# A change to a kernel

A Trainium2 kernel in Tile for eight cores. Each change is traced through the code before it is run; then its result is given, and at the end why.

## The inputs

From the reference program:

~~~python
kernel_name = 'mk_adj_resnorm_d2_adj_r2_7df60a'
~~~

The reference program's inputs, by name, type and shape, before any split over the cores:

~~~text
x: bfloat16 [16, 512, 256]
adj: bfloat16 [16, 512, 512]
L0_gnn_W1: bfloat16 [512, 256]
L0_gnn_b1: bfloat16 [512]
L0_gnn_gamma: bfloat16 [512]
L0_gnn_beta: bfloat16 [512]
L0_gnn_W2: bfloat16 [256, 512]
L0_gnn_b2: bfloat16 [256]
L1_gnn_Wv: bfloat16 [256, 256]
L1_gnn_bv: bfloat16 [256]
L1_gnn_aw: bfloat16 [512, 1]
L1_gnn_ab: bfloat16 [1]
L1_gnn_Wk: bfloat16 [3, 256, 256]
L1_gnn_bk: bfloat16 [3, 256]
~~~

## The kernel

This version passes the check below.

~~~python
import concourse.bass as bass
import concourse.tile as tile
from concourse import mybir
from concourse.masks import make_identity
BF = mybir.dt.bfloat16
F32 = mybir.dt.float32
ALU = mybir.AluOpType
ACTF = mybir.ActivationFunctionType
P = 128
C = 512
D = 256
DH = 512
EPS = 1e-5
LAG = 2
def input_shard_spec() -> dict[str, tuple]:
    return {
        "x": (("core_a", "core_b", "hbm"), None, None),
        "adj": (("core_a", "core_b", "hbm"), None, None),
    }
def kernel(tc: tile.TileContext, ins: dict, outs: list) -> None:
    nc = tc.nc
    out = outs[0][:]
    x, adj = ins["x"][:], ins["adj"][:]
    V, S, G, T = nc.vector, nc.scalar, nc.gpsimd, nc.tensor
    with (
        tc.sbuf_pool(name="const", bufs=1) as cst,
        tc.sbuf_pool(name="work", bufs=2) as wk,
        tc.sbuf_pool(name="small", bufs=2) as sml,
        tc.psum_pool(name="ps", bufs=8) as ps,
    ):
        def bank(name):
            return ps.tile([P, 512], F32, tag="bank", name=name)
        def bank2(name):
            return ps.tile([P, 512], F32, tag="bank", name=name).rearrange("p (b d) -> p b d", b=2)
        def bankT(name):
            return ps.tile([P, 2, C], BF, tag="bank", name=name)
        warm = cst.tile([P, 512], BF, name="warm")
        V.memset(warm[:], 0.0)
        ident = cst.tile([P, P], BF, name="ident")
        make_identity(nc, ident[:])
        ones = cst.tile([P, P], BF, name="ones")
        V.memset(ones[:], 1.0)
        inv = cst.tile([P, P], BF, name="inv")
        V.memset(inv[:], 1.0 / DH)
        nhalf = cst.tile([P, 4], F32, name="nhalf")
        V.memset(nhalf[:], -0.5)
        A, X = [], []
        for g in range(2):
            A.append(wk.tile([P, 4, C], BF, tag="A", name=f"A{g}"))
            X.append(wk.tile([P, 4, D], BF, tag="X", name=f"X{g}"))
        av = [adj[g].rearrange("(b p) e -> p b e", p=P) for g in range(2)]
        xv = [x[g].rearrange("(b p) e -> p b e", p=P) for g in range(2)]
        for h in range(2):
            eng = nc.sync if h == 0 else nc.scalar
            eng.dma_start(out=A[0][:, 2 * h : 2 * h + 2, :], in_=av[0][:, 2 * h : 2 * h + 2, :])
        nc.sync.dma_start(out=X[0][:], in_=xv[0])
        w1r = cst.tile([P, 4, D], BF, name="w1r")
        w2r = cst.tile([P, 2, DH], BF, name="w2r")
        nc.sync.dma_start(out=w1r[:], in_=ins["L0_gnn_W1"][:].rearrange("(b p) d -> p b d", p=P))
        nc.sync.dma_start(out=A[1][:], in_=av[1])
        vrow = cst.tile([12, P], BF, name="vrow")
        for i, nm in enumerate(("L0_gnn_b1", "L0_gnn_gamma", "L0_gnn_beta")):
            nc.gpsimd.dma_start(out=vrow[4 * i : 4 * i + 4, :], in_=ins[nm][:].rearrange("(b p) -> b p", p=P))
        nc.sync.dma_start(out=w2r[:], in_=ins["L0_gnn_W2"][:].rearrange("(b p) d -> p b d", p=P))
        nc.sync.dma_start(out=X[1][:], in_=xv[1])
        b2B = cst.tile([P, D], BF, name="b2B")
        nc.gpsimd.dma_start(out=b2B[:], in_=ins["L0_gnn_b2"][:].partition_broadcast(P))
        wkt = cst.tile([P, 3, 2, D], BF, name="wkt")
        for k in range(3):
            nc.sync.dma_start(out=wkt[:, k, :, :], in_=ins["L1_gnn_Wk"][k].rearrange("(b p) d -> p b d", p=P))
        wv = cst.tile([P, 2, D], BF, name="wv")
        nc.sync.dma_start(out=wv[:], in_=ins["L1_gnn_Wv"][:].rearrange("(b p) d -> p b d", p=P))
        awB = cst.tile([P, 2, D], BF, name="awB")
        nc.gpsimd.dma_start(
            out=awB[:], in_=ins["L1_gnn_aw"][:].rearrange("(k d) o -> k (d o)", k=2).partition_broadcast(P)
        )
        bvB = cst.tile([P, D], BF, name="bvB")
        nc.gpsimd.dma_start(out=bvB[:], in_=ins["L1_gnn_bv"][:].partition_broadcast(P))
        abB = cst.tile([P, 1], BF, name="abB")
        nc.gpsimd.dma_start(out=abB[:], in_=ins["L1_gnn_ab"][:].partition_broadcast(P))
        bk = cst.tile([3, D], BF, name="bk")
        nc.gpsimd.dma_start(out=bk[:], in_=ins["L1_gnn_bk"][:])
        pw = bank("pwarm")
        for i in range(8):
            T.matmul(pw[:], warm[:, 0:P], warm[:], start=True, stop=True)
        vcol = cst.tile([P, 12], F32, name="vcol")
        w1t = cst.tile([P, 2, DH], BF, name="w1t")
        wc = cst.tile([P, 4, D], BF, name="wc")
        wcm = cst.tile([P, 2, D], F32, name="wcm")
        def weights_a():
            pv = ps.tile([P, 12], BF, tag="bank", name="pv")
            T.transpose(pv[:], vrow[:], ident[:12, :12])
            V.tensor_copy(vcol[:], pv[:])
            p1 = ps.tile([P, 2, DH], BF, tag="bank", name="pw1")
            for db in range(2):
                for hb in range(4):
                    T.transpose(
                        p1[:, db, hb * P : (hb + 1) * P], w1r[:, hb, db * P : (db + 1) * P], ident[:]
                    )
            S.copy(w1t[:], p1[:])
        def weights_b():
            w2t = cst.tile([P, 4, D], BF, name="w2t")
            p2 = ps.tile([P, 4, D], BF, tag="bank", name="pw2")
            for hb in range(4):
                for ob in range(2):
                    T.transpose(
                        p2[:, hb, ob * P : (ob + 1) * P], w2r[:, ob, hb * P : (hb + 1) * P], ident[:]
                    )
            S.copy(w2t[:], p2[:])
            wg = cst.tile([P, 4, D], BF, name="wg")
            for hb in range(4):
                V.tensor_scalar(wg[:, hb, :], w2t[:, hb, :], vcol[:, 4 + hb : 5 + hb], None, ALU.mult)
            pm = bank2("pm")
            for hb in range(4):
                T.matmul(pm[:, 0, :], inv[:], wg[:, hb, :], start=hb == 0, stop=hb == 3)
            betaB = cst.tile([P, 4, P], BF, name="betaB")
            for hb in range(4):
                V.tensor_scalar(betaB[:, hb, :], ones[:], vcol[:, 8 + hb : 9 + hb], None, ALU.mult)
            for hb in range(4):
                T.matmul(pm[:, 1, :], betaB[:, hb, :], w2t[:, hb, :], start=hb == 0, stop=hb == 3)
            S.copy(wcm[:], pm[:])
            V.tensor_tensor(wc[:], wg[:], wcm[:, 0, :].unsqueeze(1).to_broadcast([P, 4, D]), ALU.subtract)
        vj = cst.tile([P, 2], BF, name="vj")
        viB = cst.tile([P, 2, P], BF, name="viB")
        cc = cst.tile([P, 1], F32, name="cc")
        def weights_c():
            vf = cst.tile([P, 2, 2], F32, name="vf")
            junk = cst.tile([P, D], BF, name="junk")
            for k in range(2):
                for db in range(2):
                    V.scalar_tensor_tensor(
                        junk[:], wv[:, db, :], 1.0, awB[:, k, :], ALU.mult, ALU.mult,
                        accum_out=vf[:, k, db : db + 1],
                    )
            V.tensor_copy(vj[:], vf[:, 0, :])
            for db in range(2):
                V.tensor_scalar(viB[:, db, :], ones[:], vf[:, 1, db : db + 1], None, ALU.mult)
            aws = cst.tile([P, D], F32, name="aws")
            V.tensor_tensor(aws[:], awB[:, 0, :], awB[:, 1, :], ALU.add)
            cc0 = cst.tile([P, 1], F32, name="cc0")
            V.scalar_tensor_tensor(junk[:], aws[:], 1.0, bvB[:], ALU.mult, ALU.mult, accum_out=cc0[:])
            V.tensor_tensor(cc[:], cc0[:], abB[:], ALU.add)
        every = cst.tile([P, 8, 2, 4, D], BF, name="every")
        NPC = 8
        def rstd_of(var_ap, name, n=4):
            ve = sml.tile([P, n], F32, name=name + "e")
            V.tensor_scalar(ve[:], var_ap, 0.0, EPS, ALU.max, ALU.add)
            r = sml.tile([P, n], F32, name=name + "r")
            G.tensor_tensor(r[:], ve[:], nhalf[:, 0:n], ALU.pow)
            return r
        def row_broadcast(col, name):
            dg = wk.tile([P, 4, P], BF, tag="dg", name=name + "dg")
            for cb in range(4):
                V.tensor_scalar(dg[:, cb, :], ident[:], col[:, cb : cb + 1], None, ALU.mult)
            pb = bank(name + "ps")
            T.matmul(pb[:], ones[:], dg[:].rearrange("p b c -> p (b c)"), start=True, stop=True)
            r = wk.tile([P, C], BF, tag="rb", name=name)
            S.copy(r[:], pb[:])
            return r
        def graph(g, send):
            a, xt = A[g], X[g]
            H = wk.tile([P, 4, C], BF, name="H")
            for h in range(2):
                V.tensor_scalar(H[:, 2 * h : 2 * h + 2, :], a[:, 2 * h : 2 * h + 2, :], 0.0, None, ALU.not_equal)
            AT = wk.tile([P, 4, C], BF, name="AT")
            for h in range(2):
                pt = bankT("pt")
                for e in range(2):
                    eb = 2 * h + e
                    for cb in range(4):
                        T.transpose(pt[:, e, cb * P : (cb + 1) * P], a[:, cb, eb * P : (eb + 1) * P], ident[:])
                S.copy(AT[:, 2 * h : 2 * h + 2, :], pt[:])
            x2 = wk.tile([P, 4, D], BF, name="x2")
            xb = wk.tile([P, 4, D], BF, name="xb")
            G.tensor_tensor(x2[:], xt[:], xt[:], ALU.add)
            G.tensor_tensor(xb[:], x2[:], b2B[:].unsqueeze(1).to_broadcast([P, 4, D]), ALU.add)
            pd = ps.tile([P, 4], F32, tag="bank", name="pdeg")
            for eb in range(4):
                for cb in range(4):
                    T.matmul(
                        pd[:, eb : eb + 1], H[:, cb, eb * P : (eb + 1) * P], ones[:, 0:1],
                        start=cb == 0, stop=cb == 3,
                    )
            be0 = sml.tile([P, 4], F32, name="be0")
            V.tensor_scalar(be0[:], pd[:], 1.0, None, ALU.max)
            be = sml.tile([P, 4], F32, name="be")
            V.reciprocal(be[:], be0[:])
            wd = sml.tile([P, 4], BF, name="wd")
            V.tensor_tensor(wd[:], AT[:, :, 0], be0[:], ALU.mult)
            HT = wk.tile([P, 4, C], BF, name="HT")
            for eb in range(4):
                V.tensor_scalar(HT[:, eb, :], AT[:, eb, :], 0.0, be[:, eb : eb + 1], ALU.not_equal, ALU.mult)
            yield
            P1 = wk.tile([P, 4, D], BF, name="P1")
            for h in range(2):
                p = bank2("p1")
                for k in range(2):
                    eb = 2 * h + k
                    for cb in range(4):
                        T.matmul(
                            p[:, k, :], H[:, cb, eb * P : (eb + 1) * P], xt[:, cb, :], start=cb == 0, stop=cb == 3
                        )
                S.copy(P1[:, 2 * h : 2 * h + 2, :], p[:])
            pn = ps.tile([P, 4], F32, tag="bank", name="pnode")
            for cb in range(4):
                for eb in range(4):
                    T.matmul(
                        pn[:, cb : cb + 1], HT[:, eb, cb * P : (cb + 1) * P], wd[:, eb : eb + 1],
                        start=eb == 0, stop=eb == 3,
                    )
            dn0 = sml.tile([P, 4], F32, name="dn0")
            V.tensor_scalar(dn0[:], pn[:], 1.2e-38, None, ALU.max)
            dn1 = sml.tile([P, 4], F32, name="dn1")
            V.reciprocal(dn1[:], dn0[:])
            dn = sml.tile([P, 4], F32, name="dn")
            V.scalar_tensor_tensor(dn[:], pn[:], 0.0, dn1[:], ALU.is_gt, ALU.mult)
            dB = row_broadcast(dn, "dB")
            for h in range(2):
                sl = slice(2 * h, 2 * h + 2)
                V.tensor_tensor(HT[:, sl, :], HT[:, sl, :], dB[:].unsqueeze(1).to_broadcast([P, 2, C]), ALU.mult)
            yield
            P2 = wk.tile([P, 2, C], BF, name="P2")
            for db in range(2):
                p = bank("p2")
                for eb in range(4):
                    T.matmul(p[:], P1[:, eb, db * P : (db + 1) * P], HT[:, eb, :], start=eb == 0, stop=eb == 3)
                S.copy(P2[:, db, :], p[:])
            if g == 0:
                weights_a()
            yield
            rT = wk.tile([P, 4, C], BF, name="rT")
            sq = wk.tile([P, 4, C], BF, name="sq")
            for hb in range(4):
                p = bank("p3")
                for db in range(2):
                    T.matmul(p[:], w1t[:, db, hb * P : (hb + 1) * P], P2[:, db, :], start=db == 0, stop=db == 1)
                S.activation(rT[:, hb, :], p[:], ACTF.Relu, bias=vcol[:, hb : hb + 1])
                V.tensor_tensor(sq[:, hb, :], rT[:, hb, :], rT[:, hb, :], ALU.mult)
            if g == 0:
                weights_b()
            yield
            pst = ps.tile([P, 8], F32, tag="bank", name="pst")
            for src, off in ((rT, 0), (sq, 4)):
                for cb in range(4):
                    for hb in range(4):
                        T.matmul(
                            pst[:, off + cb : off + cb + 1], src[:, hb, cb * P : (cb + 1) * P], inv[:, 0:1],
                            start=hb == 0, stop=hb == 3,
                        )
            st = sml.tile([P, 8], F32, name="st")
            V.tensor_copy(st[:], pst[:])
            mm = sml.tile([P, 4], F32, name="mm")
            V.tensor_tensor(mm[:], st[:, 0:4], st[:, 0:4], ALU.mult)
            var = sml.tile([P, 4], F32, name="var")
            V.tensor_tensor(var[:], st[:, 4:8], mm[:], ALU.subtract)
            rs = rstd_of(var[:], "rs")
            hw = wk.tile([P, 4, D], BF, name="hw")
            for h in range(2):
                p = bank2("p4")
                for k in range(2):
                    cb = 2 * h + k
                    for hb in range(4):
                        T.matmul(
                            p[:, k, :], rT[:, hb, cb * P : (cb + 1) * P], wc[:, hb, :], start=hb == 0, stop=hb == 3
                        )
                for k in range(2):
                    cb = 2 * h + k
                    V.scalar_tensor_tensor(
                        hw[:, cb, :], p[:, k, :], rs[:, cb : cb + 1], wcm[:, 1, :], ALU.mult, ALU.add
                    )
            yield
            m2 = wk.tile([P, 4, D], BF, name="m2")
            for h in range(2):
                p = bank2("p5")
                for k in range(2):
                    eb = 2 * h + k
                    for cb in range(4):
                        T.matmul(
                            p[:, k, :], H[:, cb, eb * P : (eb + 1) * P], hw[:, cb, :], start=cb == 0, stop=cb == 3
                        )
                S.copy(m2[:, 2 * h : 2 * h + 2, :], p[:])
            if g == 0:
                weights_c()
            yield
            s6 = sml.tile([P, 4, 6], F32, name="s6")
            mv = sml.tile([P, 4, 2], F32, name="mv")
            x1 = wk.tile([P, 4, D], BF, name="x1")
            pt = bankT("px")
            for h in range(2):
                p = bank2("p6")
                for k in range(2):
                    cb = 2 * h + k
                    T.matmul(p[:, k, :], ident[:], xb[:, cb, :], start=True, stop=False)
                    for eb in range(4):
                        T.matmul(
                            p[:, k, :], HT[:, eb, cb * P : (cb + 1) * P], m2[:, eb, :], start=False, stop=eb == 3
                        )
                for k in range(2):
                    cb = 2 * h + k
                    V.bn_stats(s6[:, cb, :], p[:, k, :])
                    V.bn_aggr(mv[:, cb, :], s6[:, cb, :])
                r1 = rstd_of(mv[:, 2 * h : 2 * h + 2, 1], "r1", 2)
                nm = sml.tile([P, 2], F32, name="nm")
                V.scalar_tensor_tensor(nm[:], mv[:, 2 * h : 2 * h + 2, 0], -1.0, r1[:], ALU.mult, ALU.mult)
                for k in range(2):
                    cb = 2 * h + k
                    S.activation(
                        x1[:, cb, :], p[:, k, :], ACTF.Identity, bias=nm[:, k : k + 1], scale=r1[:, k : k + 1]
                    )
                for k in range(2):
                    cb = 2 * h + k
                    for db in range(2):
                        T.transpose(pt[:, db, cb * P : (cb + 1) * P], x1[:, cb, db * P : (db + 1) * P], ident[:])
            x1T = wk.tile([P, 2, C], BF, name="x1T")
            V.tensor_copy(x1T[:], pt[:])
            yield
            pj = ps.tile([P, 4], F32, tag="bank", name="pj")
            for cb in range(4):
                for db in range(2):
                    T.matmul(
                        pj[:, cb : cb + 1], x1T[:, db, cb * P : (cb + 1) * P], vj[:, db : db + 1],
                        start=db == 0, stop=db == 1,
                    )
            sj = sml.tile([P, 4], F32, name="sj")
            V.tensor_scalar(sj[:], pj[:], cc[:], None, ALU.add)
            sj2 = sml.tile([P, 4], F32, name="sj2")
            V.tensor_scalar(sj2[:], pj[:], cc[:], 0.2, ALU.add, ALU.mult)
            pi = bank("pi")
            for db in range(2):
                T.matmul(pi[:], viB[:, db, :], x1T[:, db, :], start=db == 0, stop=db == 1)
            ex = wk.tile([P, 4, C], BF, name="ex")
            ey = wk.tile([P, 4, C], BF, name="ey")
            for h in range(2):
                for k in range(2):
                    jb = 2 * h + k
                    S.activation(ex[:, jb, :], pi[:], ACTF.Exp, bias=sj[:, jb : jb + 1])
                    S.activation(ey[:, jb, :], pi[:], ACTF.Exp, bias=sj2[:, jb : jb + 1], scale=0.2)
                sl = slice(2 * h, 2 * h + 2)
                V.tensor_tensor(ex[:, sl, :], ex[:, sl, :], ey[:, sl, :], ALU.max)
                V.tensor_tensor(ex[:, sl, :], ex[:, sl, :], AT[:, sl, :], ALU.mult)
            U2 = wk.tile([P, 4, D], BF, name="U2")
            for h in range(2):
                p = bank2("p7")
                for k in range(2):
                    cb = 2 * h + k
                    for db in range(2):
                        T.matmul(
                            p[:, k, :], x1T[:, db, cb * P : (cb + 1) * P], wkt[:, 2, db, :],
                            start=db == 0, stop=db == 1,
                        )
                S.copy(U2[:, 2 * h : 2 * h + 2, :], p[:])
            yield
            prs = ps.tile([P, 4], F32, tag="bank", name="prs")
            for ib in range(4):
                for jb in range(4):
                    T.matmul(
                        prs[:, ib : ib + 1], ex[:, jb, ib * P : (ib + 1) * P], ones[:, 0:1],
                        start=jb == 0, stop=jb == 3,
                    )
            q0 = sml.tile([P, 4], F32, name="q0")
            V.tensor_scalar(q0[:], prs[:], 1e-12, None, ALU.add)
            q = sml.tile([P, 4], F32, name="q")
            V.reciprocal(q[:], q0[:])
            qB = row_broadcast(q, "qB")
            for h in range(2):
                sl = slice(2 * h, 2 * h + 2)
                V.tensor_tensor(ex[:, sl, :], ex[:, sl, :], qB[:].unsqueeze(1).to_broadcast([P, 2, C]), ALU.mult)
            yield
            Z = wk.tile([P, 4, D], BF, name="Z")
            for h in range(2):
                p = bank2("p8")
                for k in range(2):
                    ib = 2 * h + k
                    sl = slice(ib * P, (ib + 1) * P)
                    for db in range(2):
                        T.matmul(p[:, k, :], x1T[:, db, sl], wkt[:, 1, db, :], start=db == 0, stop=False)
                    for jb in range(4):
                        T.matmul(p[:, k, :], ex[:, jb, sl], U2[:, jb, :], start=False, stop=jb == 3)
                S.copy(Z[:, 2 * h : 2 * h + 2, :], p[:])
            yield
            for h in range(2):
                p = bank2("p9")
                s7 = sml.tile([P, 2, 6], F32, name="s7")
                mv2 = sml.tile([P, 2, 2], F32, name="mv2")
                t2 = wk.tile([P, 2, D], BF, name="t2")
                for k in range(2):
                    ib = 2 * h + k
                    sl = slice(ib * P, (ib + 1) * P)
                    for db in range(2):
                        T.matmul(p[:, k, :], x1T[:, db, sl], wkt[:, 0, db, :], start=db == 0, stop=False)
                    T.matmul(p[:, k, :], ones[0:3, :], bk[:], start=False, stop=False)
                    for jb in range(4):
                        T.matmul(p[:, k, :], ex[:, jb, sl], Z[:, jb, :], start=False, stop=jb == 3)
                V.scalar_tensor_tensor(t2[:], p[:], 0.0, x1[:, 2 * h : 2 * h + 2, :], ALU.max, ALU.add)
                for k in range(2):
                    V.bn_stats(s7[:, k, :], t2[:, k, :])
                    V.bn_aggr(mv2[:, k, :], s7[:, k, :])
                r2 = rstd_of(mv2[:, :, 1], "r2", 2)
                for k in range(2):
                    o = wk.tile([P, D], BF, bufs=8, name="o")
                    V.tensor_scalar(
                        o[:], t2[:, k, :], mv2[:, k, 0:1], r2[:, k : k + 1], ALU.subtract, ALU.mult
                    )
                    send(g, 2 * h + k, o)
            yield
        with tc.collective(replica_groups=[list(range(8))], shared_outs=[every[:]], sems=NPC) as cc_:
            def send(g, ib, o):
                k = 4 * g + ib
                inc = cc_.remote_dma_broadcast_einops(
                    every[:, :, g, ib, :], o[:], remote_sem=cc_.sems[k], repeat="R p c -> S p R c"
                )
                cc_.wait_inc(cc_.sems[k], inc, acquire=[every[:, :, g, ib, :]])
                dst = out.rearrange("(r g) (b p) d -> p r g b d", g=2, p=P)[:, :, g, ib, :]
                nc.sync.dma_start(out=dst, in_=every[:, :, g, ib, :])
            lag = LAG
            gs = [graph(0, send), graph(1, send)]
            live = [True, True]
            step = 0
            while any(live):
                for g in range(2):
                    if live[g] and step >= lag * g:
                        try:
                            next(gs[g])
                        except StopIteration:
                            live[g] = False
                step += 1
~~~

## The check

Each version is built for the chip and then run in the instruction-level simulator with its race detector on. The run must end, and the outputs must be finite and agree with the reference within bounds. A version can fail by a data race, a semaphore race, a deadlock, NaN or inf, wrong values, a read of memory that it has not written, or a refusal by the build. The simulator fills memory that was never written with NaN and refuses most reads of bytes that still belong to an earlier tile. Tile gives a tile its slot at its first write; tiles of one tag take their slots in the order in which the code first writes them, while other ready work may be reordered; a deadlock over slots is found when the kernel is built.

## Change 1, to the kernel above

~~~diff
--- before.py
+++ after.py
@@ -1,6 +1,7 @@
 import concourse.bass as bass
 import concourse.tile as tile
 from concourse import mybir
+from concourse.libnrt import PhysicalAddress, get_dma_mask_from_physical, logical_to_physical_core_id
 from concourse.masks import make_identity
 BF = mybir.dt.bfloat16
 F32 = mybir.dt.float32
@@ -42,8 +43,12 @@
         V.memset(ones[:], 1.0)
         inv = cst.tile([P, P], BF, name="inv")
         V.memset(inv[:], 1.0 / DH)
-        nhalf = cst.tile([P, 4], F32, name="nhalf")
-        V.memset(nhalf[:], -0.5)
+        zcol = cst.tile([P, 1], F32, name="zcol")
+        V.memset(zcol[:], 1.0)
+        S.activation(zcol[:], zcol[:], ACTF.Ln)
+        S.activation(zcol[:], zcol[:], ACTF.Exp)
+        ident2 = cst.tile([P, P], BF, name="ident2")
+        V.tensor_scalar(ident2[:], ident[:], 2.0, None, ALU.mult)
         A, X = [], []
         for g in range(2):
             A.append(wk.tile([P, 4, C], BF, tag="A", name=f"A{g}"))
@@ -60,26 +65,30 @@
         nc.sync.dma_start(out=A[1][:], in_=av[1])
         vrow = cst.tile([12, P], BF, name="vrow")
         for i, nm in enumerate(("L0_gnn_b1", "L0_gnn_gamma", "L0_gnn_beta")):
-            nc.gpsimd.dma_start(out=vrow[4 * i : 4 * i + 4, :], in_=ins[nm][:].rearrange("(b p) -> b p", p=P))
+            nc.sync.dma_start(out=vrow[4 * i : 4 * i + 4, :], in_=ins[nm][:].rearrange("(b p) -> b p", p=P))
         nc.sync.dma_start(out=w2r[:], in_=ins["L0_gnn_W2"][:].rearrange("(b p) d -> p b d", p=P))
         nc.sync.dma_start(out=X[1][:], in_=xv[1])
         b2B = cst.tile([P, D], BF, name="b2B")
-        nc.gpsimd.dma_start(out=b2B[:], in_=ins["L0_gnn_b2"][:].partition_broadcast(P))
-        wkt = cst.tile([P, 3, 2, D], BF, name="wkt")
-        for k in range(3):
-            nc.sync.dma_start(out=wkt[:, k, :, :], in_=ins["L1_gnn_Wk"][k].rearrange("(b p) d -> p b d", p=P))
+        nc.sync.dma_start(out=b2B[:], in_=ins["L0_gnn_b2"][:].partition_broadcast(P))
+        b2h = cst.tile([P, D], BF, name="b2h")
+        V.tensor_scalar(b2h[:], b2B[:], 0.5, None, ALU.mult)
+        w0 = cst.tile([P, 2, D], BF, name="w0")
+        w12 = cst.tile([P, 2, 2, D], BF, name="w12")
+        nc.sync.dma_start(out=w0[:], in_=ins["L1_gnn_Wk"][0].rearrange("(b p) d -> p b d", p=P))
+        for k in range(2):
+            nc.sync.dma_start(out=w12[:, :, k, :], in_=ins["L1_gnn_Wk"][k + 1].rearrange("(b p) d -> p b d", p=P))
         wv = cst.tile([P, 2, D], BF, name="wv")
         nc.sync.dma_start(out=wv[:], in_=ins["L1_gnn_Wv"][:].rearrange("(b p) d -> p b d", p=P))
         awB = cst.tile([P, 2, D], BF, name="awB")
-        nc.gpsimd.dma_start(
+        nc.sync.dma_start(
             out=awB[:], in_=ins["L1_gnn_aw"][:].rearrange("(k d) o -> k (d o)", k=2).partition_broadcast(P)
         )
         bvB = cst.tile([P, D], BF, name="bvB")
-        nc.gpsimd.dma_start(out=bvB[:], in_=ins["L1_gnn_bv"][:].partition_broadcast(P))
+        nc.sync.dma_start(out=bvB[:], in_=ins["L1_gnn_bv"][:].partition_broadcast(P))
         abB = cst.tile([P, 1], BF, name="abB")
-        nc.gpsimd.dma_start(out=abB[:], in_=ins["L1_gnn_ab"][:].partition_broadcast(P))
+        nc.sync.dma_start(out=abB[:], in_=ins["L1_gnn_ab"][:].partition_broadcast(P))
         bk = cst.tile([3, D], BF, name="bk")
-        nc.gpsimd.dma_start(out=bk[:], in_=ins["L1_gnn_bk"][:])
+        nc.sync.dma_start(out=bk[:], in_=ins["L1_gnn_bk"][:])
         pw = bank("pwarm")
         for i in range(8):
             T.matmul(pw[:], warm[:, 0:P], warm[:], start=True, stop=True)
@@ -140,13 +149,15 @@
             cc0 = cst.tile([P, 1], F32, name="cc0")
             V.scalar_tensor_tensor(junk[:], aws[:], 1.0, bvB[:], ALU.mult, ALU.mult, accum_out=cc0[:])
             V.tensor_tensor(cc[:], cc0[:], abB[:], ALU.add)
-        every = cst.tile([P, 8, 2, 4, D], BF, name="every")
+        every = cst.tile([P, 7, 2, 4, D], BF, name="every")
         NPC = 8
         def rstd_of(var_ap, name, n=4):
             ve = sml.tile([P, n], F32, name=name + "e")
             V.tensor_scalar(ve[:], var_ap, 0.0, EPS, ALU.max, ALU.add)
+            ln = sml.tile([P, n], F32, name=name + "l")
+            S.activation(ln[:], ve[:], ACTF.Ln)
             r = sml.tile([P, n], F32, name=name + "r")
-            G.tensor_tensor(r[:], ve[:], nhalf[:, 0:n], ALU.pow)
+            S.activation(r[:], ln[:], ACTF.Exp, scale=-0.5)
             return r
         def row_broadcast(col, name):
             dg = wk.tile([P, 4, P], BF, tag="dg", name=name + "dg")
@@ -162,18 +173,6 @@
             H = wk.tile([P, 4, C], BF, name="H")
             for h in range(2):
                 V.tensor_scalar(H[:, 2 * h : 2 * h + 2, :], a[:, 2 * h : 2 * h + 2, :], 0.0, None, ALU.not_equal)
-            AT = wk.tile([P, 4, C], BF, name="AT")
-            for h in range(2):
-                pt = bankT("pt")
-                for e in range(2):
-                    eb = 2 * h + e
-                    for cb in range(4):
-                        T.transpose(pt[:, e, cb * P : (cb + 1) * P], a[:, cb, eb * P : (eb + 1) * P], ident[:])
-                S.copy(AT[:, 2 * h : 2 * h + 2, :], pt[:])
-            x2 = wk.tile([P, 4, D], BF, name="x2")
-            xb = wk.tile([P, 4, D], BF, name="xb")
-            G.tensor_tensor(x2[:], xt[:], xt[:], ALU.add)
-            G.tensor_tensor(xb[:], x2[:], b2B[:].unsqueeze(1).to_broadcast([P, 4, D]), ALU.add)
             pd = ps.tile([P, 4], F32, tag="bank", name="pdeg")
             for eb in range(4):
                 for cb in range(4):
@@ -181,6 +180,18 @@
                         pd[:, eb : eb + 1], H[:, cb, eb * P : (eb + 1) * P], ones[:, 0:1],
                         start=cb == 0, stop=cb == 3,
                     )
+            AT = wk.tile([P, 4, C], BF, name="AT")
+            pts = []
+            for h in range(2):
+                pt = ps.tile([P, 4, 2 * P], BF, tag="bank", name="pt")
+                pts.append(pt)
+                for e in range(4):
+                    for c in range(2):
+                        cb = 2 * h + c
+                        T.transpose(pt[:, e, c * P : (c + 1) * P], a[:, cb, e * P : (e + 1) * P], ident[:])
+                S.copy(AT[:, :, h * 2 * P : (h + 1) * 2 * P], pt[:])
+            xb = wk.tile([P, 4, D], BF, name="xb")
+            G.tensor_tensor(xb[:], xt[:], b2h[:].unsqueeze(1).to_broadcast([P, 4, D]), ALU.add)
             be0 = sml.tile([P, 4], F32, name="be0")
             V.tensor_scalar(be0[:], pd[:], 1.0, None, ALU.max)
             be = sml.tile([P, 4], F32, name="be")
@@ -215,16 +226,17 @@
             dn = sml.tile([P, 4], F32, name="dn")
             V.scalar_tensor_tensor(dn[:], pn[:], 0.0, dn1[:], ALU.is_gt, ALU.mult)
             dB = row_broadcast(dn, "dB")
+            HT2 = wk.tile([P, 4, C], BF, name="HT2")
             for h in range(2):
                 sl = slice(2 * h, 2 * h + 2)
-                V.tensor_tensor(HT[:, sl, :], HT[:, sl, :], dB[:].unsqueeze(1).to_broadcast([P, 2, C]), ALU.mult)
+                G.tensor_tensor(HT2[:, sl, :], HT[:, sl, :], dB[:].unsqueeze(1).to_broadcast([P, 2, C]), ALU.mult)
             yield
             P2 = wk.tile([P, 2, C], BF, name="P2")
             for db in range(2):
                 p = bank("p2")
                 for eb in range(4):
                     T.matmul(p[:], P1[:, eb, db * P : (db + 1) * P], HT[:, eb, :], start=eb == 0, stop=eb == 3)
-                S.copy(P2[:, db, :], p[:])
+                V.tensor_tensor(P2[:, db, :], p[:], dB[:], ALU.mult)
             if g == 0:
                 weights_a()
             yield
@@ -290,10 +302,10 @@
                 p = bank2("p6")
                 for k in range(2):
                     cb = 2 * h + k
-                    T.matmul(p[:, k, :], ident[:], xb[:, cb, :], start=True, stop=False)
+                    T.matmul(p[:, k, :], ident2[:], xb[:, cb, :], start=True, stop=False)
                     for eb in range(4):
                         T.matmul(
-                            p[:, k, :], HT[:, eb, cb * P : (cb + 1) * P], m2[:, eb, :], start=False, stop=eb == 3
+                            p[:, k, :], HT2[:, eb, cb * P : (cb + 1) * P], m2[:, eb, :], start=False, stop=eb == 3
                         )
                 for k in range(2):
                     cb = 2 * h + k
@@ -338,17 +350,15 @@
                 sl = slice(2 * h, 2 * h + 2)
                 V.tensor_tensor(ex[:, sl, :], ex[:, sl, :], ey[:, sl, :], ALU.max)
                 V.tensor_tensor(ex[:, sl, :], ex[:, sl, :], AT[:, sl, :], ALU.mult)
-            U2 = wk.tile([P, 4, D], BF, name="U2")
-            for h in range(2):
-                p = bank2("p7")
-                for k in range(2):
-                    cb = 2 * h + k
-                    for db in range(2):
-                        T.matmul(
-                            p[:, k, :], x1T[:, db, cb * P : (cb + 1) * P], wkt[:, 2, db, :],
-                            start=db == 0, stop=db == 1,
-                        )
-                S.copy(U2[:, 2 * h : 2 * h + 2, :], p[:])
+            UA = wk.tile([P, 4, 2 * D], BF, name="UA")
+            for cb in range(4):
+                p = bank("p7")
+                for db in range(2):
+                    T.matmul(
+                        p[:], x1T[:, db, cb * P : (cb + 1) * P], w12[:, db, :, :].rearrange("p k d -> p (k d)"),
+                        start=db == 0, stop=db == 1,
+                    )
+                S.copy(UA[:, cb, :], p[:])
             yield
             prs = ps.tile([P, 4], F32, tag="bank", name="prs")
             for ib in range(4):
@@ -362,21 +372,25 @@
             q = sml.tile([P, 4], F32, name="q")
             V.reciprocal(q[:], q0[:])
             qB = row_broadcast(q, "qB")
-            for h in range(2):
+            tT = wk.tile([P, 4, C], BF, name="tT")
+            for h, eng in ((0, V), (1, G)):
                 sl = slice(2 * h, 2 * h + 2)
-                V.tensor_tensor(ex[:, sl, :], ex[:, sl, :], qB[:].unsqueeze(1).to_broadcast([P, 2, C]), ALU.mult)
+                eng.tensor_tensor(tT[:, sl, :], ex[:, sl, :], qB[:].unsqueeze(1).to_broadcast([P, 2, C]), ALU.mult)
             yield
             Z = wk.tile([P, 4, D], BF, name="Z")
             for h in range(2):
                 p = bank2("p8")
                 for k in range(2):
                     ib = 2 * h + k
-                    sl = slice(ib * P, (ib + 1) * P)
-                    for db in range(2):
-                        T.matmul(p[:, k, :], x1T[:, db, sl], wkt[:, 1, db, :], start=db == 0, stop=False)
                     for jb in range(4):
-                        T.matmul(p[:, k, :], ex[:, jb, sl], U2[:, jb, :], start=False, stop=jb == 3)
-                S.copy(Z[:, 2 * h : 2 * h + 2, :], p[:])
+                        T.matmul(
+                            p[:, k, :], ex[:, jb, ib * P : (ib + 1) * P], UA[:, jb, D:], start=jb == 0, stop=jb == 3
+                        )
+                for k in range(2):
+                    ib = 2 * h + k
+                    V.scalar_tensor_tensor(
+                        Z[:, ib, :], p[:, k, :], q[:, ib : ib + 1], UA[:, ib, 0:D], ALU.mult, ALU.add
+                    )
             yield
             for h in range(2):
                 p = bank2("p9")
@@ -387,10 +401,10 @@
                     ib = 2 * h + k
                     sl = slice(ib * P, (ib + 1) * P)
                     for db in range(2):
-                        T.matmul(p[:, k, :], x1T[:, db, sl], wkt[:, 0, db, :], start=db == 0, stop=False)
+                        T.matmul(p[:, k, :], x1T[:, db, sl], w0[:, db, :], start=db == 0, stop=False)
                     T.matmul(p[:, k, :], ones[0:3, :], bk[:], start=False, stop=False)
                     for jb in range(4):
-                        T.matmul(p[:, k, :], ex[:, jb, sl], Z[:, jb, :], start=False, stop=jb == 3)
+                        T.matmul(p[:, k, :], tT[:, jb, sl], Z[:, jb, :], start=False, stop=jb == 3)
                 V.scalar_tensor_tensor(t2[:], p[:], 0.0, x1[:, 2 * h : 2 * h + 2, :], ALU.max, ALU.add)
                 for k in range(2):
                     V.bn_stats(s7[:, k, :], t2[:, k, :])
@@ -404,14 +418,32 @@
                     send(g, 2 * h + k, o)
             yield
         with tc.collective(replica_groups=[list(range(8))], shared_outs=[every[:]], sems=NPC) as cc_:
+            ov = out.rearrange("(r g) (b p) d -> p r g b d", g=2, p=P)
             def send(g, ib, o):
-                k = 4 * g + ib
-                inc = cc_.remote_dma_broadcast_einops(
-                    every[:, :, g, ib, :], o[:], remote_sem=cc_.sems[k], repeat="R p c -> S p R c"
-                )
-                cc_.wait_inc(cc_.sems[k], inc, acquire=[every[:, :, g, ib, :]])
-                dst = out.rearrange("(r g) (b p) d -> p r g b d", g=2, p=P)[:, :, g, ib, :]
-                nc.sync.dma_start(out=dst, in_=every[:, :, g, ib, :])
+                sem = cc_.sems[4 * g + ib]
+                land = every[:, :, g, ib, :]
+                nc.sync.dma_start(out=ov[:, 0, g, ib, :], in_=o[:])
+                for arm in tc.SwitchCoreId([mybir.EngineType.Pool]):
+                    rank = arm.logical % 8
+                    base = arm.logical - rank
+                    root = logical_to_physical_core_id(base, arm.node_id_4, trn_type="TRN2")
+                    if rank:
+                        pa = PhysicalAddress.from_phys(root, node_id=arm.node_id_4)
+                        cc_.remote_dma(
+                            every[:, rank - 1, g, ib, :], o[:], remote_sem=sem, pid=pa.pnc, routing_id=pa.rid,
+                            dma_engine_mask=get_dma_mask_from_physical(arm.pa.phys, root),
+                        )
+                    else:
+                        if g == 0 and ib == 0:
+                            cc_.wait_entry_barrier(synchronizes=[land])
+                        n = sum(
+                            get_dma_mask_from_physical(
+                                logical_to_physical_core_id(base + r, arm.node_id_4, trn_type="TRN2"), root
+                            ).bit_count()
+                            for r in range(1, 8)
+                        )
+                        cc_.wait_inc(sem, n, acquire=[land])
+                nc.sync.dma_start(out=ov[:, 1:8, g, ib, :], in_=land)
             lag = LAG
             gs = [graph(0, send), graph(1, send)]
             live = [True, True]
~~~

### Trace

1. The hunks in diff order:
 - Import of three address helpers.
 - `nhalf` goes. `zcol` [128,1] F32 and `ident2` [128,128] BF arrive.
 - Small loads move from gpsimd to sync. `b2h` is added. `wkt` splits into `w0` and `w12`.
 - `every` shrinks from 8 to 7 rank slots.
 - `rstd_of` becomes Ln then Exp on ScalarE, with new tags `rsl`, `r1l`, `r2l`.
 - `AT` is built after `pdeg`, in other halves. `x2` goes and `xb` changes.
 - `HT2` replaces the in-place scaling. `P2` is scaled on evacuation.
 - `p6` uses `ident2` and `HT2`.
 - `U2` becomes `UA`. `tT` is added. `Z` is rescaled by `q`.
 - `p9` reads `w0` and `tT`.
 - `send` becomes a gather to rank 0.

2. Prologue. `V.memset(zcol[:], 1.0)`, then Ln gives 0 and Exp gives 1, finite and ordered by Tile. `ident2` reads `ident` after `make_identity` and holds 2.0, exact in BF. Every `nhalf` reader is gone, since `rstd_of` was the only one. `vrow`, `b2B`, `awB`, `bvB`, `abB` and `bk` keep their shapes and dtypes. Each is a plain copy, which the Trainium skill's DMA page allows from SP. Closed.

3. `w12[:, :, k, :]` receives [128,2,256] for k=0 from `Wk[1]` and for k=1 from `Wk[2]`. The later read `w12[:, db, :, :].rearrange("p k d -> p (k d)")` is 512 contiguous columns. Columns 0..255 of the product use Wk1 and 256..511 use Wk2. One F32 bank holds 512 values, so `p7` fits exactly.

4. `rstd_of`: `ve` is at least 1e-5, so Ln is finite, and exp(-0.5 ln v) is v^-0.5. Operands are [P,4] or [P,2] in SBUF. For `r1`, n is 2 and the tile is made twice per graph, on two slots per tag. Its readers (`nm` and the two activations) come before the second slot turn in trace order. The spline error of exp is near 165 ULP, far below BF rounding. Closed.

5. `AT`: does the new tile shape fill it correctly? `pt` is [128,4,256] BF, 2048 bytes, one bank. Trip h=0, e=0, c=0 transposes `a[:, 0, 0:128]` to `pt[:, 0, 0:128]`. Last trip h=1, e=3, c=1 has cb=3, reads `a[:, 3, 384:512]` and writes `pt[:, 3, 128:256]`. The copy puts that at `AT[:, 3, 384:512]`, where the old loop put it. Each transpose has an even count and a 4-byte-aligned start, so halfwords pair correctly. The list `pts` only keeps Python references.

6. PSUM order: `pdeg` is written before both `pt` tiles and read by `be0` after them. Can its slot block them? Three of eight slots are in use, and the reader `be0` needs only `pd`, so no cycle arises. Closed.

7. `xb` is x + b2/2 on GpSimd, all in SBUF. `T.matmul(p[:, k, :], ident2[:], xb[:, cb, :], start=True, stop=False)` adds 2x + b2, as the old `x2` path did, with one rounding fewer. `b2h` is written by VectorE after the `b2B` load, before any `xb`.

8. Scaling: the old `P2` column c was the sum over `HT*dB[c]`. The new one multiplies `p[:]` by `dB[:]`, both [128,512], with the node index on the free axis. They agree. One input is PSUM and the other SBUF, which is legal on VectorE. `HT` is no longer overwritten, and `HT2` takes the scaled copy for `p6`. Both halves are written by GpSimd, and all four blocks are read at `HT2[:, eb, ...]`.

9. `dB` shares tag `rb` with `qB`, two slots, and is now read one stage later. With lag 2 the first writes are: g0 `dB` at step 1, g1 `dB` at step 3, g0 `qB` at step 8, g1 `qB` at step 10. The g0 `P2` reads come at step 2 and the g1 ones at step 4, each before its slot's next tenant. No cycle.

10. `UA`, `tT`, `Z`: `ex[:, jb, ib*P:(ib+1)*P]` unscaled times `UA[:, jb, D:]` gives rows i. The factor `q[:, ib:ib+1]` is per row i, then `UA[:, ib, 0:D]` adds x1·Wk1. This equals the old normalised product plus the direct term. `start=jb == 0` opens k=0, which finishes before k=1 opens in the same bank, so clearing the written-bits does no harm. `tT` halves come from V (blocks 0,1) and G (2,3); p9 reads all four with `w0`.

11. Space in bytes. In `wk`, eleven tags of 4096, nine of 2048 and three of 1024 make 66560, doubled 133120. `o` adds 4096 and `every` 28672. Constants are about 26.9 KB and small tiles a few KB. The sum is near 195 KB against about 212,800 usable. Fits.

12. `send` indices: rank 1 writes `every[:, 0, g, ib, :]` and rank 7 writes `every[:, 6, g, ib, :]`. `land` is [128,7,256] and `ov[:, 1:8, g, ib, :]` is [128,7,256]. Rank 0's own block goes by `ov[:, 0, g, ib, :]` from `o`. On rank 0 every output block is covered. `o` has eight buffers for eight tiles, so none is reused.

13. Semaphores: index `4*g+ib` runs 0..7 with `NPC = 8`, one per piece. Each sender uses the mask from its physical id to `root`, and the root sums `.bit_count()` over r=1..7 with the same function. Only the full sum is awaited, so no partial total passes. `cc_.wait_inc(sem, n, acquire=[land])` precedes the output DMA that reads `land`. Whether `remote_dma` counts one per mask bit is not in the printed lines, but the sum is consistent with the mask handed to it.

14. Entry: the root alone calls `wait_entry_barrier`, once, at g=0, ib=0. Do senders write too early? `every` has no other local writer or tenant, so an early landing overwrites nothing. How `remote_dma` waits for the peer is not printed.

15. Non-root cores: after the switch, `nc.sync.dma_start(out=ov[:, 1:8, g, ib, :], in_=land)` runs everywhere. On ranks 1..7 nothing writes `land`, so NaN-filled bytes are copied, and slot 0 gets the local block. Their `out` is wrong. Does the check read it? The printed code has no output placement. The gather is built so that only rank 0 has a complete result. If all eight outputs were compared, or a DMA read of unwritten SBUF were refused, this would fail. The printed lines do not settle it.

16. Weighing: the arithmetic, slots, banks and space close. The riskiest access is the `land` read. On rank 0 `cc_.wait_inc(sem, n, acquire=[land])` closes it; on other ranks it stays open and matters only if their output or the read itself is checked. The forecast is a pass, with that unwritten read as the main alternative.

Verdict before the run: it passes the check (chance of passing: 66 in 100).

### Result

The version read memory that it had not written, or went out of bounds.

~~~text
concourse.bass_interp.WorkerFailure: Worker process crashed during simulation: 3 (exit code 1), 8 (exit code 1)
Worker 3 raised RuntimeError: Attempt to read data for sbuf tensor every_175 (id: 35) accessed memory that's uninitialized
(The other workers' errors are in this exception's `raised`, and on stderr.)
~~~

## Trying a fix

Step 15 found this fault. `every_175` in the message is the tile `every`; worker 3 stopped on reading it uninitialized, likely as a non-root rank copying `land` after the join. The copy needs to run only in the root's arm, behind `cc_.wait_inc(sem, n, acquire=[land])`.

~~~diff
--- before.py
+++ after.py
@@ -444,5 +444,5 @@
                         )
                         cc_.wait_inc(sem, n, acquire=[land])
-                nc.sync.dma_start(out=ov[:, 1:8, g, ib, :], in_=land)
+                        nc.gpsimd.dma_start(out=ov[:, 1:8, g, ib, :], in_=land)
             lag = LAG
             gs = [graph(0, send), graph(1, send)]
~~~

Only rank 0 now reads `land`, and that read waits for its own arm's count. The copy is issued from Pool, the one engine the switch names. Rank 0's Pool may be held at each piece, but no printed sender work depends on its later work, so no cycle appears. Space is unchanged. The remaining risk is that the outputs of ranks 1 to 7, now incomplete, are compared, or that the unprinted entry rules fail. Chance of passing: 77 in 100.

The patched version passed the check.

The run confirms that ranks 1 to 7 need not store `land`; it passed in the simulator, not on a chip. The patch cures the fault by removing the unwritten read, and keeps the gather. It gives up the store's place on the SP queue: rank 0's Pool waits instead. The store of `o` to `ov[:, 0, g, ib, :]` still runs on all ranks, where only rank 0 needs it.

## Why change 1 failed

A read of a landing buffer is sound only on a core where its bytes have been written, by a peer's data or by the core itself. Each sender's `remote_dma` goes to `root` alone, and no core writes its own `every`. `cc_.wait_inc` stands in the `else` arm alone; the join pads the other arms' counts but brings no bytes.

Before the change the store also ran on every core. It was safe because the broadcast pushed every core's piece into every core's `every`, and the store waited for that count.

The read check is the simulator's. On a chip, unpatched ranks 1 to 7 would store stale bytes (not run).

The trace in hindsight. Step 15 found the real place and stated that on ranks 1 to 7 "nothing writes `land`". It went wrong in letting the store pass, on the ground that "The printed lines do not settle it". They did. The check fills unwritten memory with NaN and lists a read of unwritten memory as a failure, and `in_=land` stands outside the arms. "so NaN-filled bytes are copied" was already that failure, wherever `out` lies. The pass of the patched version, whose ranks 1 to 7 still lack a complete output, shows that the copy was the obstacle and not a comparison of their outputs.

Step 16 then called the read an alternative instead of the finding.

Step 13's claim that `wait_inc` "precedes" the output DMA holds as a wait for data only on rank 0. Steps 11 and 12 hold in their tag counts and in the eight buffers of `o`.

Step 7's "one rounding fewer" is false in effect. Doubling x and halving b2 are exact in BF barring overflow and underflow, so the old path and the new one each round once, in the addition. This played no part in the failure.

To carry over. When a broadcast to all cores becomes a gather to one, check every read of the landing buffer that stays outside the per-core arms. On each core that receives nothing there and writes nothing there itself, that read is of unwritten memory, whatever is done with the bytes.
